# A change to a kernel

A Trainium2 kernel in raw Bass. Each change is traced through the code before it is run; then its result is given, and at the end why.

## The inputs

From the reference program:

~~~python
kernel_name = 'mk_conv_seq_d2_conv_nhwc512_r2_5fb94e'
~~~

The reference program's inputs, by name, type and shape:

~~~text
x: float32 [4, 32, 32, 256]
L0_conv_ln_g: float32 [256]
L0_conv_ln_b: float32 [256]
L0_conv_wq: float32 [256, 256]
L0_conv_bq: float32 [256]
L0_conv_wv: float32 [256, 256]
L0_conv_bv: float32 [256]
L0_conv_dw_w: float32 [256, 1, 7, 7]
L0_conv_dw_b: float32 [256]
L0_conv_pw_w: float32 [2, 256, 1, 1]
L0_conv_mq_w: float32 [256, 256]
L0_conv_mq_b: float32 [256]
L0_conv_mk_w: float32 [256, 256]
L0_conv_mk_b: float32 [256]
L0_conv_mv_w: float32 [256, 256]
L0_conv_mv_b: float32 [256]
L0_conv_mo_w: float32 [256, 256]
L0_conv_mo_b: float32 [256]
L0_conv_mlp_w: float32 [256, 256]
L0_conv_mlp_b: float32 [256]
L1_conv_w_theta: float32 [256, 32]
L1_conv_b_theta: float32 [32]
L1_conv_w_phi: float32 [256, 32]
L1_conv_b_phi: float32 [32]
L1_conv_w_g: float32 [256, 128]
L1_conv_b_g: float32 [128]
L1_conv_w_o: float32 [128, 256]
L1_conv_b_o: float32 [256]
L1_conv_sigma: float32 []
~~~

## The kernel

This version passes the check below. Parts that the changes do not touch are left out, as marked.

~~~python
from contextlib import ExitStack
import numpy as np
import concourse.bass as bass
from concourse import mybir
F32 = mybir.dt.float32
F32R = mybir.dt.float32r
I32 = mybir.dt.int32
ALU = mybir.AluOpType
ACT = mybir.ActivationFunctionType
AX = mybir.AxisListType
P = 128
B, H, W, C = 4, 32, 32, 256
HW = H * W
NT = HW // P
CB = C // P
R, KS = 2, 7
HG_, WG_ = H // R, W // R
S_ = HG_ * WG_
NH = 8
HD = C // NH
HQ = P // HD
NHG = NH // HQ
NJ = HW // C
C8, C2 = C // 8, C // 2
EPS = 1e-5
PADW = W + 2 * (KS // 2)
PLANE = 20
CROWS = HG_ + 2
UNITS = NHG * NJ
# ... lines 30 to 40 stand in the diff
    p = np.arange(P)
# ... lines 42 to 52 stand in the diff
    def __init__(self, sem, per, unit=1):
        self.sem, self.per, self.unit = sem, per, unit
    def at(self, b, n):
        assert 1 <= n <= self.per
        return (b * self.per + n) * self.unit
class Use:
    def __init__(self, tile, filled, drained, earlier):
        self.tile, self.filled, self.drained = tile, filled, drained
        self.empty, self.full, self.done = earlier, earlier + 1, earlier + 1
class Ring:
    def __init__(self, tiles, filled, drained, order):
        self.order = order
        self.uses = {key: Use(tiles[n % len(tiles)], filled[n % len(tiles)], drained[n % len(tiles)], n // len(tiles))
# ... lines 66 to 68 left out
    def use(self, *key):
        return self.uses[key]
    def opening(self, *key):
        assert self.order[self.opened] == key, (self.order[self.opened], key)
        self.opened += 1
        return self.uses[key]
def unit_of(b, s, back):
    at = UNITS * b + s - back
    return divmod(at, UNITS) if 0 <= at < UNITS * B else None
def slots():
# ... lines 79 to 85 stand in the diff
        cur, front, post, fin = b < B, n < B, 0 <= m < B, 0 <= mm < B
        if unit_of(b, s, 1):
            order += [("mxt", *unit_of(b, s, 1))]
        if s == 0:
            order += [("den", mm)] * fin + [("o", mm, cb, jp) for cb in range(2) for jp in range(2)] * fin
            order += [("znt", m, 0, kt) for kt in range(CB)] * post
            order += [("qimg", n, 0, jp) for jp in range(2)] * front
        if s == 1:
            order += [("mlp", m, 0, jp) for jp in range(2)] * post + [("qimg", n, 1, jp) for jp in range(2)] * front
        if s == 2:
            order += [("vh", b)] * cur + [("conv", n, 0)] * front + [("yt", m, 0, kt) for kt in range(CB)] * post
        if s == 3:
            order += ([("z", m, 1, jp) for jp in range(2)] + [("tp", m, 0), ("g", m, 0)]) * post
            order += [("qh", n, 0, hg) for hg in range(NHG)] * front
        if s == 4:
            order += [("znt", m, 1, kt) for kt in range(CB)] * post + [("conv", n, 1)] * front
            order += [("mlp", m, 1, jp) for jp in range(2)] * post
# ... lines 103 to 109 stand in the diff
    return order
def score_order():
    order = []
    for b, s in slots():
        for half in range(2):
            order += [("s", b, s, half)] * (b < B)
        if s == 6 and 0 <= b - 1 < B:
            order += [("s1", b - 1, lh) for lh in range(2)]
    return order
def shifted_order():
    order = []
    for b, s in slots():
        for pr in range(2):
            order += [("t", *unit_of(b, s, 2), pr)] if unit_of(b, s, 2) else []
        if s == 7 and 0 <= b - 1 < B:
            order += [("t1", b - 1, lh) for lh in range(2)]
    return order
# ... lines 127 to 132 stand in the diff
            return ctx.enter_context(nc.sbuf_tensor(name, shape, dt))
        def sem(name):
# ... lines 135 to 141 stand in the diff
        w_vh = sb("w_vh", [P, CB, C])
        mo = sb("mo", [P, CB, C])
        mlp = sb("mlp", [P, CB, C])
        w_tp = sb("w_tp", [P, CB, 4 * C8])
        w_g = sb("w_g", [P, CB, C2])
        w_o = sb("w_o", [P, C])
        bq_all = sb("bq_all", [P, 2, C])
        lng_all = sb("lng_all", [P, C])
        lnb_all = sb("lnb_all", [P, C])
        mob_all = sb("mob_all", [P, C])
        bo_all = sb("bo_all", [P, C])
        bvh_all = sb("bvh_all", [P, C])
        cols = sb("cols", [P, 3, 32])
        bq_c, bv_c = cols[:, 0, 0:2], cols[:, 0, 2:4]
        mqb_c, mkb_c = cols[:, 1, 4:6], cols[:, 1, 6:8]
        lng_c, lnb_c, dwb_c = cols[:, 0, 8:10], cols[:, 0, 10:12], cols[:, 2, 12:14]
        pw_c = cols[:, 2, 14:18]
# ... lines 159 to 165 stand in the diff
        mlpb_hl = sb("mlpb_hl", [BIAS_ROWS, C], F32R)
# ... lines 167 to 179 stand in the diff
        st1 = sb("st1", [P, NT, 6])
        mv1 = sb("mv1", [P, NT, 2])
        rs1 = sb("rs1", [P, NT])
        k_st = sb("k_st", [P, 2, HQ, NHG, S_], F32R)
        q_st = sb("q_st", [P, NH, HW], F32R)
        vh = sb("vh", [P, 2, C])
        mx = sb("mx", [P, 2, 2, HQ])
        mx_t = sb("mx_t", [P, 2, S_], F32R)
# ... lines 188 to 195 left out
        mv2 = sb("mv2", [P, NT, 2])
        rs2 = sb("rs2", [P, NT])
        zt = sb("zt", [P, CB, HW])
        prob1 = zt
        th_st = sb("th_st", [P, HW], F32R)
        ph_st = sb("ph_st", [P, S_], F32R)
# ... lines 202 to 208 stand in the diff
        tmp = prob[:].rearrange("p a h m s -> p (a h m s)")
        t_wv, t_mqp, t_mkp, t_mv, t_wqt, t_wvt = [
            tmp[:, n * 512:(n + 1) * 512].rearrange("p (t c) -> p t c", t=2) for n in range(6)]
        t_bv = tmp[:, 3072:3072 + 256].rearrange("p (t c) -> p t c", t=2)
        m32 = tmp[:, 3328:3328 + 32]
# ... lines 214 to 220 stand in the diff
            "p (q r x) -> p q r x", q=2, r=PLANE)
        cstack0 = z_all[:].rearrange("p a k j c -> p (a k j c)")[:, 0:4 * CROWS * PADW].rearrange(
            "p (k r x) -> p k r x", k=4, r=CROWS)
        ps_s = ctx.enter_context(nc.psum_tensor("ps_s", [P, 4, S_], F32))
        ps_t = ctx.enter_context(nc.psum_tensor("ps_t", [P, 4, S_], F32))
        ps_v = ctx.enter_context(nc.psum_tensor("ps_v", [P, 2, S_], F32))
        ps_d = [ctx.enter_context(nc.psum_tensor(f"ps_d{k}", [P, 2, S_], F32)) for k in range(3)]
        def ring_of(name, tiles, order):
            return Ring(tiles, [sem(f"{name}{k}_filled") for k in range(len(tiles))],
                        [sem(f"{name}{k}_drained") for k in range(len(tiles))], order)
        dense = ring_of("dense", ps_d, dense_order())
# ... lines 232 to 234 left out
        def signal(name, per, unit=1):
            return Signal(sem(name), per, unit)
        setup_pe = sem("setup_products")
        setup_dve = sem("setup_copies")
        setup_pool = sem("setup_fills")
# ... lines 240 to 242 left out
        z_in = signal("z_in", 1, 16)
        z_biased = signal("z_biased", 4)
        bias_rows_done = sem("bias_rows_done")
        ln1_stat = signal("ln1_stat", NT)
        ln1_aggr = signal("ln1_aggr", NT)
        ln1_log = signal("ln1_log", 1)
        ln1_dev = signal("ln1_dev", 1)
        ln1_scaled = signal("ln1_scaled", NT)
# ... lines 251 to 260 stand in the diff
        q_in = [signal(f"q_in{half}", 3 * NHG, 16) for half in range(2)]
        max_hi = signal("max_hi", UNITS)
        max_in = [signal(f"max_in{k}", UNITS, 16) for k in range(2)]
        den_log = signal("den_log", UNITS)
        rden_done = signal("rden_done", UNITS)
        ln2_stat = signal("ln2_stat", NT)
        ln2_aggr = signal("ln2_aggr", NT)
        ln2_log = signal("ln2_log", 2)
# ... lines 269 to 279 left out
        class Loads:
            def __init__(self, name):
                self.sem, self.pairs = sem(name), []
            def add(self, dst, src):
# ... lines 284 to 288 left out
            def start(self, sp):
                for dst, src in self.pairs:
                    sp.dma_start(dst, src).then_inc(self.sem, 16)
            def wait(self, eng):
                eng.wait_ge(self.sem, 16 * len(self.pairs))
        for_q, for_norm, for_conv, for_fused, for_rest = [
# ... lines 295 to 302 left out
        for at, name in ((0, "bq"), (2, "bv"), (4, "mq_b"), (6, "mk_b"), (8, "ln_g"), (10, "ln_b"), (12, "dw_b")):
# ... lines 304 to 335 left out
        def over_rows(row, n):
            return row[:].rearrange("p (a c) -> p a c", a=1).broadcast_to([P, n, C])
        def by_rows_of(ps):
            return ps.rearrange("p a s -> p (a s)").rearrange("p (q j) -> p j q", j=NJ)
        def unit_at(u):
            cb, hg, jp = u // 4, (u % 4) // 2, u % 2
            return hg, cb * HALF + jp * S_
        block = ctx.enter_context(nc.Block())
        @block.sync
# ... lines 345 to 352 stand in the diff
                    sp.wait_ge(out_stored.sem, out_stored.at(b - 2, 2))
                elif b == 0:
                    k = dense.use("conv", 0, 1)
                    sp.wait_ge(k.filled, k.full)
                sp.dma_start(z[b % 2], x_rows[b].rearrange("(k p j) c -> p k j c", k=2, j=NJ)).then_inc(z_in.sem, 16)
            def stack_conv(b, cb):
                for jp in range(2):
                    k = dense.use("qimg", b, cb, jp)
                    sp.wait_ge(k.drained, k.done)
                if b and cb:
                    k = dense.use("conv", b, 0)
                    sp.wait_ge(k.filled, k.full)
                elif b:
                    sp.wait_ge(k_in.sem, k_in.at(b - 1, 3))
# ... lines 367 to 371 left out
            def stack_q(b, half):
                for hg in range(NHG):
                    k = dense.use("qh", b, half, hg)
                    sp.wait_ge(k.drained, k.done)
                if b:
                    k = t_ring.use("t", b - 1, 4 * half + 3, 1)
                    sp.wait_ge(k.filled, k.full)
# ... lines 379 to 383 left out
            def stack_k(b):
                k = dense.use("kh", b)
                sp.wait_ge(k.drained, k.done)
# ... lines 387 to 389 left out
            def store(b):
                rows = out_rows[b].rearrange("(k p j) c -> p k j c", k=2, j=NJ)
                for cb in range(2):
                    for jp in range(2):
                        k = dense.use("o", b, cb, jp)
                        sp.wait_ge(k.drained, k.done)
                    sp.dma_start(rows[:, cb], z[b % 2][:, cb]).then_inc(out_stored.sem, 16)
# ... lines 397 to 419 left out
            sp.wait_ge(setup_pool, 3)
# ... lines 421 to 430 left out
            sp.wait_ge(out_stored.sem, out_stored.at(B - 1, 2))
        @block.tensor
        def _(pe):
# ... lines 434 to 444 left out
            def setup_vectors():
                for_q.wait(pe)
# ... lines 447 to 452 left out
            def setup_queries():
                for_fused.wait(pe)
# ... lines 455 to 463 left out
            def setup_values():
# ... lines 465 to 467 left out
                pe.wait_ge(setup_pool, 8)
# ... lines 469 to 471 left out
            def open_bank(ring, *key):
                k = ring.opening(*key)
                if k.empty:
                    pe.wait_ge(k.drained, k.empty)
                return k.tile
            def close_bank(ins, ring, *key):
                ins.then_inc(ring.use(*key).filled, 1)
            def read_by(ring, *key):
                k = ring.use(*key)
                pe.wait_ge(k.drained, k.done)
            def q_image(b, cb):
                for jp in range(2):
                    ps = open_bank(dense, "qimg", b, cb, jp)
                    if cb == 0:
                        pe.wait_ge(xln_ready.sem, xln_ready.at(b, (jp + 1) * NJ))
# ... lines 487 to 492 left out
            def conv(b, cb):
                ps = open_bank(dense, "conv", b, cb)
                pe.wait_ge(conv_in[cb].sem, conv_in[cb].at(b, 4))
                for hi in range(2):
                    for dx in range(KS):
                        for k in range(4):
                            ins = pe.matmul(
                                ps[32 * k:32 * k + 32, 0, :], conv_w[:, cb * 4 + k, hi, dx, :],
                                conv_tile(b, cb)[:, k, 2 * hi:2 * hi + HG_, dx:dx + 2 * WG_ - 1:2],
                                start=hi == 0 and dx == 0, stop=hi == 1 and dx == KS - 1)
                close_bank(ins, dense, "conv", b, cb)
            def offsets(b):
# ... lines 505 to 513 stand in the diff
                    ps = open_bank(dense, "qh", b, half, hg)
                    for kt in range(2):
# ... lines 516 to 534 stand in the diff
                                        start=st == 0, stop=st == 1)
                close_bank(ins, dense, "kh", b)
            def value_rows(b):
                ps = open_bank(dense, "vh", b)
                for rb in range(2):
                    for st in range(2):
                        ins = pe.matmul(ps[:, rb, :], samp[:, st, rb * P:(rb + 1) * P], w_vh[:, st, :],
                                        start=st == 0, stop=st == 1)
                close_bank(ins, dense, "vh", b)
            def scores(b, u, half):
# ... lines 545 to 547 left out
                if u % 4 == 0 and half == 0:
                    pe.wait_ge(q_in[u // 4].sem, q_in[u // 4].at(b, 3 * NHG))
# ... lines 550 to 665 left out
            def mix1(b):
# ... lines 667 to 669 left out
                for mt in range(2):
                    for q in range(4):
                        rows = prob1[:, mt].rearrange("p (cb j q r) -> p q cb j r", cb=2, q=4, j=NJ)[:, q]
# ... lines 673 to 686 left out
            def slot(b, s):
# ... lines 688 to 742 left out
                if s == 4 and post:
                    mlp_rows(m, 1)
                if s == 5 and post:
# ... lines 746 to 753 stand in the diff
                        keys(n)
                if s == 7:
                    if b == 0:
                        for_rest.wait(pe)
# ... lines 758 to 765 left out
            setup_queries()
            pe.wait_ge(setup_pool, 7)
            conv(0, 0)
# ... lines 769 to 780 stand in the diff
            pe.wait_ge(bias_rows_done, 5)
            for b, s in slots():
                slot(b, s)
        def await_bank(eng, ring, *key):
            k = ring.use(*key)
            eng.wait_ge(k.filled, k.full)
            return k.tile
        def drain(ins, ring, *key):
            ins.then_inc(ring.use(*key).drained, 1)
        @block.scalar
        def _(act):
# ... lines 792 to 796 left out
            def row_deviation(b):
                with_exp()
                act.wait_ge(ln1_aggr.sem, ln1_aggr.at(b, NT))
                act.activation(rs1[:], mv1[:, :, 1], ACT.Ln, bias=eps[:]).then_inc(ln1_log.sem, 1)
                act.wait_ge(ln1_log.sem, ln1_log.at(b, 1))
                act.activation(rs1[:], rs1[:], ACT.Exp, scale=-0.5).then_inc(ln1_dev.sem, 1)
            def residual_deviation(b, cb):
                with_exp()
                rows = slice(cb * NJ, (cb + 1) * NJ)
                act.wait_ge(ln2_aggr.sem, ln2_aggr.at(b, (cb + 1) * NJ))
                act.activation(rs2[:, rows], mv2[:, rows, 1], ACT.Ln, bias=eps[:]).then_inc(ln2_log.sem, 1)
                act.wait_ge(ln2_log.sem, ln2_log.at(b, cb + 1))
                act.activation(rs2[:, rows], rs2[:, rows], ACT.Exp, scale=-0.5).then_inc(ln2_dev.sem, 1)
            def conv_gelu(b, cb):
                tables[0] = "gelu"
                if cb == 0:
                    k = dense.use("conv", b, cb)
                    act.wait_ge(k.drained, k.done)
                    act.activation(gel[:, cb, :], gel[:, cb, :], ACT.Gelu).then_inc(conv_done.sem, 1)
                else:
                    ps = await_bank(act, dense, "conv", b, cb)
                    drain(act.activation(gel[:, cb, :], ps[:, 0, :], ACT.Gelu, bias=dwb_c[:, cb:cb + 1]),
                          dense, "conv", b, cb)
# ... lines 820 to 827 stand in the diff
                elif b:
                    act.wait_ge(q_in[1].sem, q_in[1].at(b - 1, 3 * NHG))
                for hg in range(NHG):
# ... lines 831 to 850 stand in the diff
                    ins = act.activation(k_parts[:, 0, hg, :], ps[:, hg, :], ACT.Identity, bias=bkh_c[:, hg:hg + 1])
                ins.then_inc(k_hi_done.sem, 1)
            def max_out(b, u):
                ps = await_bank(act, dense, "mxt", b, u)
# ... lines 855 to 857 left out
                act.activation(mx_t[0:HQ, u % 2, :], ps[0:HQ, 0, :], ACT.Copy).then_inc(max_hi.sem, 1)
            def exps(b, u, pr):
                with_exp()
                await_bank(act, t_ring, "t", b, u, pr)
                if pr == 0 and UNITS * b + u >= 2:
                    await_bank(act, v_ring, "v", *divmod(UNITS * b + u - 2, UNITS))
                drain(act.activation(prob[:, u % 2, 2 * pr:2 * pr + 2].rearrange("p h m s -> p (h m) s"), ps_t[:],
                                     ACT.Exp), t_ring, "t", b, u, pr)
            def denominators(b, u):
                with_exp()
                await_bank(act, v_ring, "v", b, u)
# ... lines 869 to 873 left out
                act.activation(rden[:], rden[:], ACT.Exp, scale=-1.0).then_inc(rden_done.sem, 1)
            def norm_turned(b, cb):
                for kt in range(CB):
                    ps = await_bank(act, dense, "znt", b, cb, kt)
                    drain(act.activation(zt[:, kt, cb * HALF:(cb + 1) * HALF], ps[:].rearrange("p a s -> p (a s)"),
                                         ACT.Identity, bias=lnb_c[:, kt:kt + 1], scale=lng_c[:, kt:kt + 1]),
                          dense, "znt", b, cb, kt)
            def mlp_gelu(b, cb):
                tables[0] = "gelu"
                for jp in range(2):
                    ps = await_bank(act, dense, "mlp", b, cb, jp)
                    drain(act.activation(mid[:, 2 * jp:2 * jp + 2, :], ps[:], ACT.Gelu), dense, "mlp", b, cb, jp)
            def output_turned(b, cb):
                for kt in range(CB):
                    ps = await_bank(act, dense, "yt", b, cb, kt)
                    drain(act.activation(
                        zt[:, kt, cb * HALF:(cb + 1) * HALF].rearrange("p (q j) -> p q j", j=NJ),
                        ps[:].rearrange("p a (c q) -> p q (a c)", c=2), ACT.Copy), dense, "yt", b, cb, kt)
            def theta_hi(b, lh):
                ps = await_bank(act, dense, "tp", b, lh)
                act.activation(th_st[0:3 * C8, lh * HALF:(lh + 1) * HALF].rearrange("p (j q) -> p j q", j=NJ),
                               by_rows_of(ps[0:3 * C8]), ACT.Identity, bias=bth_c[0:3 * C8]).then_inc(th_hi.sem, 1)
            def max_out1(b):
                ps = await_bank(act, dense, "mxt1", b)
                if b:
                    act.wait_ge(max1_in.sem, max1_in.at(b - 1, 2))
                act.activation(mx1_t[:, 0, :], ps[0:4, 0, :], ACT.Copy).then_inc(max1_hi.sem, 1)
            def exps1(b, lh):
                with_exp()
                await_bank(act, t_ring, "t1", b, lh)
                drain(act.activation(prob1[:, :, lh * HALF:(lh + 1) * HALF],
                                     ps_t[:].rearrange("p (m a) s -> p m (a s)", m=2), ACT.Exp), t_ring, "t1", b, lh)
            def slot(b, s):
# ... lines 907 to 916 left out
                if s == 0 and post:
                    norm_turned(m, 0)
                if s == 1 and post:
# ... lines 920 to 927 stand in the diff
                    max_out1(m)
                if s == 7 and n + 1 < B:
                    row_deviation(n + 1)
# ... lines 931 to 943 left out
                    conv_gelu(n, 1)
                if s == 4 and post:
# ... lines 946 to 955 stand in the diff
                    exps1(m, 1)
                if s == 7 and cur:
                    residual_deviation(b, 0)
            act.wait_ge(setup_pool, 1)
            row_deviation(0)
            conv_gelu(0, 0)
            conv_gelu(0, 1)
# ... lines 963 to 972 stand in the diff
            for b, s in slots():
                slot(b, s)
        @block.vector
        def _(dve):
# ... lines 977 to 982 left out
            def setup_orders():
                for_conv.wait(dve)
# ... lines 985 to 993 left out
            def setup_queries():
                for_fused.wait(dve)
# ... lines 996 to 1003 left out
                dve.tensor_tensor(bqh_c, ps_v[:, 1, 0:2], mqb_c, ALU.add).then_inc(setup_dve, 1)
                dve.tensor_tensor(bkh_c, ps_v[:, 1, 2:4], mkb_c, ALU.add).then_inc(setup_dve, 1)
            def setup_values():
# ... lines 1007 to 1011 left out
                dve.tensor_tensor(bvh_all[:], ps_s[:, 2, :], mvb_all[:], ALU.add).then_inc(setup_dve, 1)
            def bias_row_parts():
                for_norm.wait(dve)
                dve.wait_ge(bias_rows_done, 2)
                lo = BIAS_ROWS - 1
                dve.tensor_copy(mlpb_hl[0:1], mlpb_all[0:1]).then_inc(bias_rows_done, 1)
                dve.tensor_copy(mlpb_hl[lo:lo + 1], mlpb_all[lo:lo + 1]).then_inc(bias_rows_done, 1)
                dve.wait_ge(bias_rows_done, 4)
                dve.tensor_tensor(mlpb_hl[lo:lo + 1], mlpb_all[lo:lo + 1], mlpb_hl[lo:lo + 1].bitcast(F32),
                                  ALU.subtract).then_inc(bias_rows_done, 1)
            def row_stats(b):
                dve.wait_ge(xa_in.sem, xa_in.at(b, 1))
                for t in range(NT):
                    dve.bn_stats(st1[:, t, :], xa[:, t, :]).then_inc(ln1_stat.sem, 1)
                dve.wait_ge(ln1_stat.sem, ln1_stat.at(b, NT))
                for t in range(NT):
                    dve.bn_aggr(mv1[:, t, :], st1[:, t, :]).then_inc(ln1_aggr.sem, 1)
            def row_norm(b, tiles):
                if b and 0 in tiles:
                    for hg in range(NHG):
                        await_bank(dve, dense, "qh", b - 1, 1, hg)
                if 0 in tiles:
                    dve.wait_ge(ln1_aggr.sem, ln1_aggr.at(b, NT))
                for t in tiles:
                    dve.scalar_tensor_tensor(xln[:, t, :], xa[:, t, :], mv1[:, t, 0:1], lng_all[:], ALU.subtract,
                                             ALU.mult).then_inc(ln1_scaled.sem, 1)
                dve.wait_ge(ln1_dev.sem, ln1_dev.at(b, 1))
                for t in tiles:
                    dve.wait_ge(ln1_scaled.sem, ln1_scaled.at(b, t + 1))
                    dve.scalar_tensor_tensor(xln[:, t, :], xln[:, t, :], rs1[:, t:t + 1], lnb_all[:], ALU.mult,
                                             ALU.add).then_inc(xln_ready.sem, 1)
            def q_image(b, cb):
# ... lines 1044 to 1049 left out
                for jp in range(2):
                    ps = await_bank(dve, dense, "qimg", b, cb, jp)
                    drain(dve.tensor_tensor(
# ... lines 1053 to 1055 left out
            def query_lo(b, half):
                for hg in range(NHG):
                    ps = await_bank(dve, dense, "qh", b, half, hg)
                    dve.wait_ge(q_hi_done.sem, q_hi_done.at(b, 2 * half + hg + 1))
                    drain(dve.scalar_tensor_tensor(q_parts[:, 1, hg, :], ps[:].rearrange("p a s -> p (a s)"),
                                                   bqh_c[:, hg:hg + 1], q_parts[:, 0, hg, :].bitcast(F32),
                                                   ALU.add, ALU.subtract), dense, "qh", b, half, hg)
            def conv_out(b, cb):
                ps = await_bank(dve, dense, "conv", b, cb)
                drain(dve.tensor_scalar(gel[:, cb, :], ps[:, 0, :], dwb_c[:, cb:cb + 1], None, ALU.add),
# ... lines 1066 to 1082 stand in the diff
                for hg in range(NHG):
                    ins = dve.scalar_tensor_tensor(k_parts[:, 1, hg, :], ps[:, hg, :], bkh_c[:, hg:hg + 1],
                                                   k_parts[:, 0, hg, :].bitcast(F32), ALU.add, ALU.subtract)
                drain(ins, dense, "kh", b)
            def value_rows(b):
                ps = await_bank(dve, dense, "vh", b)
                drain(dve.tensor_tensor(vh[:], ps[:], over_rows(bvh_all, 2), ALU.add), dense, "vh", b)
            def maxima(b, u, half):
                await_bank(dve, s_ring, "s", b, u, half)
                if half == 0 and UNITS * b + u >= 2:
                    await_bank(dve, dense, "mxt", *divmod(UNITS * b + u - 2, UNITS))
                drain(dve.tensor_reduce(mx[:, u % 2, half, :], ps_s[:], AX.X, ALU.max), s_ring, "s", b, u, half)
            def maxima_lo(b, u):
                ps = await_bank(dve, dense, "mxt", b, u)
                dve.wait_ge(max_hi.sem, max_hi.at(b, u + 1))
                drain(dve.tensor_tensor(mx_t[32:32 + HQ, u % 2, :], ps[0:HQ, 0, :], mx_t[0:HQ, u % 2, :].bitcast(F32),
                                        ALU.subtract), dense, "mxt", b, u)
            def normalise(b, u):
                hg, c0 = unit_at(u)
                dve.wait_ge(rden_done.sem, rden_done.at(b, u + 1))
                drain(dve.tensor_tensor(att[:, hg, c0:c0 + S_], ps_v[:, 0, :], rden[:], ALU.mult), v_ring, "v", b, u)
            def residual(b, cb):
                if cb == 0:
                    dve.wait_ge(z_biased.sem, z_biased.at(b, 4))
                for jp in range(2):
                    ps = await_bank(dve, dense, "z", b, cb, jp)
                    part = z[b % 2][:, cb, 2 * jp:2 * jp + 2, :]
                    drain(dve.tensor_tensor(part, ps[:], part, ALU.add), dense, "z", b, cb, jp)
# ... lines 1111 to 1120 left out
            def residual_norm(b, cb):
# ... lines 1122 to 1126 left out
                for j in range(NJ):
                    n = cb * NJ + j
                    dve.tensor_scalar(zn[:, j, :], z[b % 2][:, cb, j, :], mv2[:, n, 0:1], rs2[:, n:n + 1],
                                      ALU.subtract, ALU.mult).then_inc(zn_done.sem, 1)
            def outputs(b, cb):
                for jp in range(2):
# ... lines 1133 to 1135 left out
                    dve.tensor_tensor(part, part, mid[:, 2 * jp:2 * jp + 2, :], ALU.add).then_inc(y_done.sem, 1)
# ... lines 1137 to 1141 left out
            def theta_phi(b, lh):
                ps = await_bank(dve, dense, "tp", b, lh)
# ... lines 1144 to 1146 left out
                dve.scalar_tensor_tensor(part, by_rows_of(ps[mid_rows]), bth_c[mid_rows], part.bitcast(F32), ALU.add,
                                         ALU.subtract).then_inc(th_lo.sem, 1)
                drain(pooled(ps[3 * C8:4 * C8], ph_pool[:, lh * P:(lh + 1) * P]), dense, "tp", b, lh)
            def g_rows(b, lh):
                ps = await_bank(dve, dense, "g", b, lh)
                drain(pooled(ps[:], g_pool[:, lh * P:(lh + 1) * P]), dense, "g", b, lh)
            def phi_parts(b):
# ... lines 1154 to 1156 left out
                bias = bph_c[2 * C8:3 * C8]
                for row in range(3):
                    dve.tensor_scalar(ph_st[row * C8:(row + 1) * C8], ph_pool, bias, None,
                                      ALU.add).then_inc(ph_step.sem, 1)
                dve.wait_ge(ph_step.sem, ph_step.at(b, 3))
                lo = ph_st[2 * C8:3 * C8]
                dve.scalar_tensor_tensor(lo, ph_pool, bias, lo.bitcast(F32), ALU.add,
                                         ALU.subtract).then_inc(ph_step.sem, 1)
            def g_biased(b):
# ... lines 1166 to 1168 left out
                dve.tensor_scalar(g_pool[:], g_pool[:], bg_c, None, ALU.add).then_inc(g_bias.sem, 1)
            def maxima1(b, lh):
                await_bank(dve, s_ring, "s1", b, lh)
                drain(dve.tensor_reduce(mx1[:, lh, :], ps_s[:], AX.X, ALU.max), s_ring, "s1", b, lh)
            def maxima1_lo(b):
                ps = await_bank(dve, dense, "mxt1", b)
                dve.wait_ge(max1_hi.sem, max1_hi.at(b, 1))
                drain(dve.tensor_tensor(mx1_t[:, 1, :], ps[0:4, 0, :], mx1_t[:, 0, :].bitcast(F32), ALU.subtract),
                      dense, "mxt1", b)
            def g_projected(b):
                ps = await_bank(dve, dense, "gwo", b)
                drain(dve.tensor_tensor(gwo[:], ps[:], over_rows(bo_all, 2), ALU.add), dense, "gwo", b)
            def result(b):
                ps = await_bank(dve, dense, "den", b)
                drain(dve.transpose(rden1[:], ps[:, 0, :]), dense, "den", b)
                k = dense.use("den", b)
                dve.wait_ge(k.drained, k.done)
                dve.reciprocal(rd1[:], rden1[:, 0:S_:32]).then_inc(rd1_step.sem, 1)
                dve.wait_ge(rd1_step.sem, rd1_step.at(b, 1))
                dve.tensor_scalar(rd1[:], rd1[:], sigma[:], None, ALU.mult).then_inc(rd1_step.sem, 1)
                dve.wait_ge(rd1_step.sem, rd1_step.at(b, 2))
                for cb in range(2):
                    for jp in range(2):
                        ps = await_bank(dve, dense, "o", b, cb, jp)
# ... lines 1193 to 1197 left out
                        drain(ins, dense, "o", b, cb, jp)
            def slot(b, s):
# ... lines 1200 to 1217 left out
                if s == 0 and front:
                    row_norm(n, range(NJ, NT))
                if s == 2 and cur:
                    value_rows(b)
                if s == 2 and front:
                    conv_out(n, 0)
# ... lines 1224 to 1229 stand in the diff
                    g_rows(m, 1)
                    g_biased(m)
                if s == 7 and post:
                    maxima1_lo(m)
                if s == 7 and n + 1 < B:
# ... lines 1235 to 1248 left out
                    query_lo(n, 0)
                if s == 3 and post:
                    residual_norm(m, 1)
# ... lines 1252 to 1258 stand in the diff
                if s == 6 and front:
                    key_lo(n)
                if s == 7 and cur:
                    if b == 0:
                        for_rest.wait(dve)
                    residual(b, 0)
                if s == 7 and n + 1 < B:
                    row_norm(n + 1, range(NJ))
            row_stats(0)
            for_norm.wait(dve)
            row_norm(0, range(NT))
            setup_orders()
            dve.wait_ge(setup_pool, 4)
            q_image(0, 0)
            setup_columns()
            dve.wait_ge(setup_pool, 5)
# ... lines 1275 to 1277 left out
            dve.wait_ge(setup_dve, D_QUERY)
            conv_out(0, 0)
            query_lo(0, 0)
# ... lines 1281 to 1287 stand in the diff
            row_norm(1, range(NJ))
            for b, s in slots():
                slot(b, s)
        @block.gpsimd
        def _(pool):
            def bias_rows(b):
                pool.wait_ge(z_in.sem, z_in.at(b, 1))
                for half in range(2):
                    for jp in range(2):
                        part = z[b % 2][:, half, 2 * jp:2 * jp + 2, :]
                        pool.tensor_tensor(part, part, over_rows(mob_all, 2), ALU.add).then_inc(z_biased.sem, 1)
            def max_row(b, u):
                hg, c0 = unit_at(u)
                for part in range(2):
# ... lines 1302 to 1306 left out
                    pool.dma_start(q_st[96 + part:97 + part, hg * HQ:(hg + 1) * HQ, c0:c0 + S_].bitcast(F32),
                                   mx_t[32 * part:32 * part + HQ, u % 2, :].bitcast(F32)).then_inc(max_in[u % 2].sem, 16)
            def max_row1(b):
                for part in range(2):
                    if part == 0:
                        pool.wait_ge(max1_hi.sem, max1_hi.at(b, 1))
                    else:
                        k = dense.use("mxt1", b)
# ... lines 1315 to 1324 stand in the diff
                    bias_rows(b)
            pool.memset(eps[:], EPS).then_inc(setup_pool, 1)
            pool.memset(dw_g[:], 0.0).then_inc(setup_pool, 1)
            pool.memset(vec_rows[:], 0.0).then_inc(setup_pool, 1)
            pool.memset(qpad[:], 0.0).then_inc(setup_pool, 1)
            pool.memset(qpad0, 0.0).then_inc(setup_pool, 1)
            pool.memset(ones[:], 1.0).then_inc(setup_pool, 1)
            for_conv.wait(pool)
            for_q.wait(pool)
            pool.tensor_tensor(
                conv_w[:].rearrange("p k h x c -> p (k h x) c"),
                dw_g[:].rearrange("p k h (x a) -> p (k h x) a", a=1).broadcast_to([P, 8 * 2 * KS, 32]),
                m32.rearrange("p (a c) -> p a c", a=1).broadcast_to([P, 8 * 2 * KS, 32]),
# ... lines 1338 to 1346 stand in the diff
_INS = ['x', 'L0_conv_ln_g', 'L0_conv_ln_b', 'L0_conv_wq', 'L0_conv_bq', 'L0_conv_wv', 'L0_conv_bv', 'L0_conv_dw_w',
        'L0_conv_dw_b', 'L0_conv_pw_w', 'L0_conv_mq_w', 'L0_conv_mq_b', 'L0_conv_mk_w', 'L0_conv_mk_b',
        'L0_conv_mv_w', 'L0_conv_mv_b', 'L0_conv_mo_w', 'L0_conv_mo_b', 'L0_conv_mlp_w', 'L0_conv_mlp_b',
# ... lines 1350 to 1368 left out
~~~

## The check

Each version is built for the chip and then run in the instruction-level simulator with its race detector on. The run must end, and the outputs must be finite and agree with the reference within bounds. A version can fail by a data race, a semaphore race, a deadlock, NaN or inf, wrong values, a read of memory that it has not written, or a refusal by the build. The simulator fills memory that was never written with NaN and refuses most reads of bytes that still belong to an earlier tile.

## Change 1, to the kernel above

~~~diff
--- before.py
+++ after.py
@@ -30,11 +30,10 @@
 HALF = HW // 2
 N_ROWS = 21
 BIAS_ROWS = 33
+ROUND = float(2 ** 23)
 K_ID = 0
 K_REF = K_ID + P
-K_XP = K_REF + 2 * S_
-K_YP = K_XP + 1
-K_M32 = K_YP + NT
+K_M32 = K_REF + 4
 K_N = K_M32 + 32
 def shape_constants():
     k = np.zeros((P, K_N), np.float32)
@@ -42,11 +41,9 @@
     k[:, K_ID:K_ID + P] = np.eye(P)
     ref_x = (np.arange(WG_, dtype=np.float32) + np.float32(0.5)) * np.float32(2.0 / WG_) - np.float32(1.0)
     ref_y = (np.arange(HG_, dtype=np.float32) + np.float32(0.5)) * np.float32(2.0 / HG_) - np.float32(1.0)
-    k[:, K_REF:K_REF + S_] = np.repeat(ref_x, HG_)[None]
-    k[:, K_REF + S_:K_REF + 2 * S_] = np.tile(ref_y, WG_)[None]
-    k[:, K_XP] = -(p % W)
-    for t in range(NT):
-        k[:, K_YP + t] = -((P // W) * t + p // W)
+    for st in range(2):
+        k[:, K_REF + 2 * st] = ref_x[(st * P + p) // HG_]
+        k[:, K_REF + 2 * st + 1] = ref_y[(st * P + p) % HG_]
     k[:, K_M32:K_M32 + 32] = (p[:, None] % 32 == np.arange(32)[None])
     return k
 class Signal:
@@ -79,7 +76,7 @@
     return [(b, s) for b in range(B + 1) for s in range(UNITS)] + [(B + 1, 0)]
 def dense_order():
     order = [("qimg", 0, cb, jp) for cb in range(CB) for jp in range(2)] + [("conv", 0, cb) for cb in range(CB)]
-    order += [("qh", 0, 0, hg) for hg in range(NHG)] + [("off", 0), ("samp", 0), ("kh", 0)]
+    order += [("qh", 0, 0, hg) for hg in range(NHG)] + [("off", 0), ("kh", 0)]
     order += [("qh", 0, 1, hg) for hg in range(NHG)]
     for b, s in slots():
         n, m, mm = b + 1, b - 1, b - 2
@@ -103,7 +100,7 @@
         if s == 5:
             order += [("off", n)] * front + [("yt", m, 1, kt) for kt in range(CB)] * post
         if s == 6:
-            order += [("tp", m, 1), ("g", m, 1)] * post + [("samp", n), ("kh", n)] * front
+            order += [("tp", m, 1), ("g", m, 1)] * post + [("kh", n)] * front
         if s == 7:
             order += [("mxt1", m)] * post + [("qh", n, 1, hg) for hg in range(NHG)] * front + [("gwo", m)] * post
             order += [("z", b, 0, jp) for jp in range(2)] * cur
@@ -127,6 +124,7 @@
 def build(nc, a, out):
     x_rows = a["x"].rearrange("b h w c -> b (h w) c")
     out_rows = out.rearrange("b h w c -> b (h w) c")
+    row_pairs = a["x"].rearrange("b (h k) w c -> (b h) (k w c)", k=2).rearrange("n (m c) -> (n m) c", c=2 * C)
     ctx = ExitStack()
     with ctx:
         def sb(name, shape, dt=F32):
@@ -135,7 +133,7 @@
             return ctx.enter_context(nc.semaphore(name))
         consts = sb("consts", [P, K_M32])
         ident = consts[:, K_ID:K_ID + P]
-        refs = consts[:, K_REF:K_REF + 2 * S_]
+        refs = consts[:, K_REF:K_REF + 4]
         wq = sb("wq", [P, CB, C])
         w_qh = sb("w_qh", [P, CB, C])
         w_kh = sb("w_kh", [P, CB, C])
@@ -159,7 +157,6 @@
         bth_c, bph_c, bg_c = cols[:, 0, 18:19], cols[:, 0, 19:20], cols[:, 0, 20:21]
         sigma = sb("sigma", [P, 1])
         bqh_c, bkh_c = cols[:, 0, 22:24], cols[:, 0, 24:26]
-        pw_all = sb("pw_all", [P, CB, 2, P])
         conv_w = sb("conv_w", [P, 8, 2, KS, 32])
         ones = sb("ones", [P, 32])
         eps = sb("eps", [P, 1])
@@ -167,13 +164,18 @@
         ones_r = sb("ones_r", [BIAS_ROWS, P], F32R)
         xa = sb("xa", [P, NT, C])
         xln = sb("xln", [P, NT, C])
-        hat = sb("hat", [P, NT, S_])
+        corners = sb("corners", [P, 2, 2, 2 * C])
         qpad = sb("qpad", [P, 2, PLANE, PADW])
         cstack = sb("cstack", [P, 4, CROWS, PADW])
         gel = sb("gel", [P, CB, S_])
-        pos = gel
         samp = gel
-        hat_x = sb("hat_x", [P, S_])
+        pos = sb("pos", [P, 4])
+        base = sb("base", [P, 4])
+        rows = sb("rows", [P, 2])
+        row_of = sb("row_of", [P, 2, 2], I32)
+        ramps = sb("ramps", [P, 2, 4])
+        falling = sb("falling", [P, 8])
+        corner_w = sb("corner_w", [P, 2, 2, 2])
         q_parts = sb("q_parts", [P, 2, NHG, HALF], F32R)
         k_parts = cstack[:].rearrange("p k r x -> p (k r x)")[:, 0:2 * NHG * S_].rearrange(
             "p (a g s) -> p a g s", a=2, g=NHG).bitcast(F32R)
@@ -202,7 +204,7 @@
         ph_pool = mx_t[2 * C8:3 * C8, 0, :].bitcast(F32)
         g_pool = sb("g_pool", [P, S_])
         gwo = sb("gwo", [P, 2, C])
-        rden1 = hat_x
+        rden1 = sb("rden1", [P, S_])
         rd1 = sb("rd1", [P, NT])
         mx1 = sb("mx1", [P, 2, 4])
         mx1_t = mx_t[96:96 + 4]
@@ -214,7 +216,7 @@
         t_mq = zt[:, 0, 0:512].rearrange("p (t c) -> p t c", t=2)
         t_mk = zt[:, 0, 512:1024].rearrange("p (t c) -> p t c", t=2)
         mvb_all = zt[:, 1, 0:C]
-        mlpb_all = hat_x
+        mlpb_all = rden1
         vec_rows = zt[0:N_ROWS, 1, C:C + 3 * P].rearrange("p (n c) -> p n c", n=3)
         dw_g = zt[:, 1, 640:640 + 16 * KS].rearrange("p (k h x) -> p k h x", k=8, h=2)
         qpad0 = att[:].rearrange("p g s -> p (g s)")[:, 0:2 * PLANE * PADW].rearrange(
@@ -251,10 +253,11 @@
         xln_ready = signal("xln_ready", NT)
         conv_in = [signal(f"conv_in{cb}", 4, 16) for cb in range(CB)]
         conv_done = signal("conv_gelu", 1)
-        pos_step = signal("pos_step", 3)
-        hat_dist = signal("hat_dist", 1 + NT)
-        hat_relu = signal("hat_relu", 2)
-        hat_done = signal("hat_done", 1)
+        pos_step = signal("pos_step", 7)
+        row_done = signal("row_done", 2)
+        ramp_step = signal("ramp_step", 6)
+        corners_in = [signal(f"corners_in{st}", 2, 16) for st in range(2)]
+        samp_step = signal("samp_step", 8)
         k_hi_done = signal("k_hi_done", 1)
         k_in = signal("k_in", 3, 16)
         q_hi_done = signal("q_hi_done", 2 * NHG)
@@ -345,8 +348,7 @@
         def _(sp):
             def load_a(b):
                 if b:
-                    k = dense.use("samp", b - 1)
-                    sp.wait_ge(k.filled, k.full)
+                    sp.wait_ge(xln_ready.sem, xln_ready.at(b - 1, NT))
                 sp.dma_start(xa[:], x_rows[b].rearrange("(t p) c -> p t c", p=P)).then_inc(xa_in.sem, 16)
             def load_z(b):
                 if b >= 2:
@@ -505,9 +507,10 @@
                 ps = open_bank(dense, "off", b)
                 pe.wait_ge(conv_done.sem, conv_done.at(b, 1))
                 read_by(dense, "conv", b, 1)
-                for o in range(2):
+                for st in range(2):
                     for kt in range(CB):
-                        ins = pe.matmul(ps[:, o, :], pw_all[:, kt, o, :], gel[:, kt, :], start=kt == 0, stop=kt == 1)
+                        ins = pe.matmul(ps[:, 0, 2 * st:2 * st + 2], gel[:, kt, st * P:(st + 1) * P], pw_c[:, kt:4:2],
+                                        start=kt == 0, stop=kt == 1)
                 close_bank(ins, dense, "off", b)
             def queries(b, half):
                 for hg in range(NHG):
@@ -516,19 +519,9 @@
                         ins = pe.matmul(ps[:].rearrange("p a s -> p (a s)"), w_qh[:, kt, hg * P:(hg + 1) * P],
                                         xln[:, kt:NT:2, half * P:(half + 1) * P], start=kt == 0, stop=kt == 1)
                     close_bank(ins, dense, "qh", b, half, hg)
-            def sample(b, st):
-                if st == 0:
-                    open_bank(dense, "samp", b)
-                    pe.wait_ge(hat_done.sem, hat_done.at(b, 1))
-                ps = dense.use("samp", b).tile
-                for t in range(NT):
-                    ins = pe.matmul(ps[:, st, :], hat[:, t, st * P:(st + 1) * P], xa[:, t, :],
-                                    start=t == 0, stop=t == NT - 1)
-                if st == 1:
-                    close_bank(ins, dense, "samp", b)
             def keys(b):
                 ps = open_bank(dense, "kh", b)
-                read_by(dense, "samp", b)
+                pe.wait_ge(samp_step.sem, samp_step.at(b, 8))
                 for hg in range(NHG):
                     for st in range(2):
                         ins = pe.matmul(ps[:, hg, :], w_kh[:, st, hg * P:(hg + 1) * P], samp[:, st, :],
@@ -746,8 +739,6 @@
                     turn_output(m, 1)
                 if s == 6:
                     for st in range(2):
-                        if front:
-                            sample(n, st)
                         if post:
                             scores1(m, st)
                     if front:
@@ -769,12 +760,9 @@
             conv(0, 1)
             pe.wait_ge(setup_dve, D_QUERY)
             queries(0, 0)
-            pe.wait_ge(setup_pool, 9)
             offsets(0)
             setup_values()
             pe.wait_ge(setup_dve, D_ALL)
-            sample(0, 0)
-            sample(0, 1)
             keys(0)
             queries(0, 1)
             pe.wait_ge(minus_rows, 2)
@@ -820,8 +808,7 @@
             def offset_tanh(b):
                 tables[0] = "gelu"
                 ps = await_bank(act, dense, "off", b)
-                drain(act.activation(pos[:].rearrange("p a s -> p (a s)"), ps[:].rearrange("p a s -> p (a s)"),
-                                     ACT.Tanh), dense, "off", b)
+                drain(act.activation(pos[:], ps[:, 0, 0:4], ACT.Tanh), dense, "off", b)
             def query_hi(b, half):
                 if half:
                     act.wait_ge(q_in[0].sem, q_in[0].at(b, 3 * NHG))
@@ -831,20 +818,6 @@
                     ps = await_bank(act, dense, "qh", b, half, hg)
                     act.activation(q_parts[:, 0, hg, :], ps[:].rearrange("p a s -> p (a s)"),
                                    ACT.Identity, bias=bqh_c[:, hg:hg + 1]).then_inc(q_hi_done.sem, 1)
-            def hat_distances(b):
-                act.wait_ge(pos_step.sem, pos_step.at(b, 3))
-                act.activation(hat_x[:], pos[:, 1, :], ACT.Abs, bias=consts[:, K_XP:K_XP + 1]).then_inc(hat_dist.sem, 1)
-                for t in range(NT):
-                    act.activation(hat[:, t, :], pos[:, 0, :], ACT.Abs,
-                                   bias=consts[:, K_YP + t:K_YP + t + 1]).then_inc(hat_dist.sem, 1)
-            def hat_ramps(b):
-                act.wait_ge(hat_dist.sem, hat_dist.at(b, 1))
-                act.activation(hat_x[:], hat_x[:], ACT.Relu, bias=1.0, scale=-1.0).then_inc(hat_relu.sem, 1)
-                act.wait_ge(hat_dist.sem, hat_dist.at(b, 1 + NT))
-                act.activation(hat[:], hat[:], ACT.Relu, bias=1.0, scale=-1.0).then_inc(hat_relu.sem, 1)
-            def sampled(b):
-                ps = await_bank(act, dense, "samp", b)
-                drain(act.activation(samp[:], ps[:], ACT.Copy), dense, "samp", b)
             def key_hi(b):
                 ps = await_bank(act, dense, "kh", b)
                 for hg in range(NHG):
@@ -920,8 +893,6 @@
                     mlp_gelu(m, 0)
                 if s == 4 and post:
                     norm_turned(m, 1)
-                if s == 5 and front:
-                    hat_distances(n)
                 if s == 6 and post:
                     theta_hi(m, 1)
                 if s == 7 and post:
@@ -946,10 +917,7 @@
                     mlp_gelu(m, 1)
                 if s == 5 and post:
                     output_turned(m, 1)
-                if s == 5 and front:
-                    hat_ramps(n)
                 if s == 6 and front:
-                    sampled(n)
                     key_hi(n)
                 if s == 7 and post:
                     exps1(m, 0)
@@ -963,10 +931,6 @@
             act.wait_ge(setup_dve, D_QUERY)
             query_hi(0, 0)
             offset_tanh(0)
-            for_q.wait(act)
-            hat_distances(0)
-            hat_ramps(0)
-            sampled(0)
             key_hi(0)
             query_hi(0, 1)
             row_deviation(1)
@@ -1066,17 +1030,57 @@
                       dense, "conv", b, cb)
             def positions(b):
                 k = dense.use("off", b)
-                flat = pos[:].rearrange("p a s -> p (a s)")
                 dve.wait_ge(k.drained, k.done)
-                dve.tensor_tensor(flat, flat, refs, ALU.add).then_inc(pos_step.sem, 1)
+                dve.tensor_tensor(pos[:], pos[:], refs, ALU.add).then_inc(pos_step.sem, 1)
                 dve.wait_ge(pos_step.sem, pos_step.at(b, 1))
-                dve.tensor_scalar(flat, flat, 1.0, float(H // R) / 2.0, ALU.add, ALU.mult).then_inc(pos_step.sem, 1)
+                dve.tensor_scalar(pos[:], pos[:], 1.0, float(H // R) / 2.0, ALU.add, ALU.mult).then_inc(pos_step.sem, 1)
                 dve.wait_ge(pos_step.sem, pos_step.at(b, 2))
-                dve.tensor_scalar(flat, flat, 1.0, 0.5 * (W - 1), ALU.add, ALU.mult).then_inc(pos_step.sem, 1)
-            def hats(b):
-                dve.wait_ge(hat_relu.sem, hat_relu.at(b, 2))
-                dve.tensor_tensor(hat[:], hat[:], hat_x[:].rearrange("p (a s) -> p a s", a=1).broadcast_to([P, NT, S_]),
-                                  ALU.mult).then_inc(hat_done.sem, 1)
+                dve.tensor_scalar(pos[:], pos[:], 1.0, 0.5 * (W - 1), ALU.add, ALU.mult).then_inc(pos_step.sem, 1)
+                dve.wait_ge(pos_step.sem, pos_step.at(b, 3))
+                dve.tensor_scalar(base[:], pos[:], -0.5, 0.0, ALU.add, ALU.max).then_inc(pos_step.sem, 1)
+                dve.wait_ge(pos_step.sem, pos_step.at(b, 4))
+                dve.tensor_scalar(base[:], base[:], float(W - 2), ROUND, ALU.min, ALU.add).then_inc(pos_step.sem, 1)
+                dve.wait_ge(pos_step.sem, pos_step.at(b, 5))
+                dve.tensor_scalar(base[:], base[:], ROUND, None, ALU.subtract).then_inc(pos_step.sem, 1)
+                dve.wait_ge(pos_step.sem, pos_step.at(b, 6))
+                dve.scalar_tensor_tensor(rows[:], base[:, 0:4:2], float(W), base[:, 1:4:2], ALU.mult,
+                                         ALU.add).then_inc(pos_step.sem, 1)
+                dve.wait_ge(pos_step.sem, pos_step.at(b, 7))
+                for below in range(2):
+                    dve.tensor_scalar(row_of[:, below, :], rows[:], float(b * HW + below * W), float(C), ALU.add,
+                                      ALU.mult).then_inc(row_done.sem, 1)
+            def corner_weights(b):
+                dve.tensor_tensor(ramps[:, 0, :], pos[:], base[:], ALU.subtract).then_inc(ramp_step.sem, 1)
+                dve.scalar_tensor_tensor(ramps[:, 1, :], base[:], 1.0, pos[:], ALU.add, ALU.subtract
+                                         ).then_inc(ramp_step.sem, 1)
+                dve.wait_ge(ramp_step.sem, ramp_step.at(b, 2))
+                flat = ramps[:].rearrange("p c k -> p (c k)")
+                dve.tensor_scalar(falling[:], flat, -1.0, 1.0, ALU.mult, ALU.add).then_inc(ramp_step.sem, 1)
+                dve.wait_ge(ramp_step.sem, ramp_step.at(b, 3))
+                dve.scalar_tensor_tensor(falling[:], flat, 1.0, falling[:], ALU.add, ALU.min).then_inc(ramp_step.sem, 1)
+                dve.wait_ge(ramp_step.sem, ramp_step.at(b, 4))
+                dve.tensor_scalar(flat, falling[:], 0.0, None, ALU.max).then_inc(ramp_step.sem, 1)
+                dve.wait_ge(ramp_step.sem, ramp_step.at(b, 5))
+                by_axis = ramps[:].rearrange("p c (s o) -> p o c s", o=2)
+                down = by_axis[:, 0].rearrange("p (c a) s -> p c a s", a=1).broadcast_to([P, 2, 2, 2])
+                across = by_axis[:, 1].rearrange("p (a c) s -> p a c s", a=1).broadcast_to([P, 2, 2, 2])
+                dve.tensor_tensor(corner_w[:], down, across, ALU.mult).then_inc(ramp_step.sem, 1)
+            def sampled(b):
+                for st in range(2):
+                    dve.wait_ge(corners_in[st].sem, corners_in[st].at(b, 2))
+                    if st == 0:
+                        dve.wait_ge(ramp_step.sem, ramp_step.at(b, 6))
+                    for n in range(4):
+                        below, right = divmod(n, 2)
+                        corner = corners[:, st, below, right * C:(right + 1) * C]
+                        weight = corner_w[:, below, right, st:st + 1]
+                        if n == 0:
+                            ins = dve.tensor_scalar(samp[:, st, :], corner, weight, None, ALU.mult)
+                        else:
+                            dve.wait_ge(samp_step.sem, samp_step.at(b, 4 * st + n))
+                            ins = dve.scalar_tensor_tensor(samp[:, st, :], corner, weight, samp[:, st, :], ALU.mult,
+                                                           ALU.add)
+                        ins.then_inc(samp_step.sem, 1)
             def key_lo(b):
                 ps = await_bank(dve, dense, "kh", b)
                 dve.wait_ge(k_hi_done.sem, k_hi_done.at(b, 1))
@@ -1224,6 +1228,8 @@
                 if s == 3 and post:
                     residual(m, 1)
                     theta_phi(m, 0)
+                if s == 6 and front:
+                    sampled(n)
                 if s == 6 and post:
                     theta_phi(m, 1)
                     phi_parts(m)
@@ -1252,7 +1258,7 @@
                 if s == 4 and post:
                     outputs(m, 1)
                 if s == 5 and front:
-                    hats(n)
+                    corner_weights(n)
                 if s == 6 and post:
                     maxima1(m, 0)
                     maxima1(m, 1)
@@ -1281,7 +1287,8 @@
             positions(0)
             setup_values()
             dve.wait_ge(setup_dve, D_ALL)
-            hats(0)
+            corner_weights(0)
+            sampled(0)
             key_lo(0)
             query_lo(0, 1)
             row_stats(1)
@@ -1315,10 +1322,23 @@
                         pool.wait_ge(k.drained, k.done)
                     pool.dma_start(th_st[96 + part:97 + part, :].bitcast(F32),
                                    mx1_t[:, part, :].bitcast(F32)).then_inc(max1_in.sem, 16)
+            def gather(b):
+                if b:
+                    pool.wait_ge(samp_step.sem, samp_step.at(b - 1, 8))
+                for st in range(2):
+                    for below in range(2):
+                        if st == 0:
+                            pool.wait_ge(row_done.sem, row_done.at(b, below + 1))
+                        pool.indirect_dma_start(
+                            corners[:, st, below, :], None, row_pairs,
+                            bass.IndirectOffsetOnAxis(ap=row_of[:, below, st:st + 1], axis=1)
+                        ).then_inc(corners_in[st].sem, 16)
             def slot(b, s):
-                m = b - 1
+                n, m = b + 1, b - 1
                 if unit_of(b, s, 1):
                     max_row(*unit_of(b, s, 1))
+                if s == 5 and n < B:
+                    gather(n)
                 if s == 7 and 0 <= m < B:
                     max_row1(m)
                 if s == 4 and b < B:
@@ -1338,9 +1358,7 @@
                 ALU.mult).then_inc(setup_pool, 1)
             pool.wait_ge(setup_dve, D_COLS)
             pool.tensor_copy(t_bv, bv_c.rearrange("p (t a) -> p t a", a=1).broadcast_to([P, 2, P])).then_inc(setup_pool, 1)
-            pool.tensor_copy(pw_all[:].rearrange("p t o c -> p o t c"),
-                             pw_c.rearrange("p (o t a) -> p o t a", o=2, a=1).broadcast_to([P, 2, CB, P])
-                             ).then_inc(setup_pool, 1)
+            gather(0)
             for_rest.wait(pool)
             for b, s in slots():
                 slot(b, s)
~~~

### Trace

1. Hunks in order.
- Constants: `K_XP`/`K_YP` go; `refs` becomes 4 columns; `ROUND` = 2^23.
- `dense_order`: both `samp` uses go.
- `row_pairs`: a view of x.
- SBUF: `pw_all`, `hat`, `hat_x` go. `corners` [P,2,2,512], `pos`, `base`, `rows`, `row_of` (I32), `ramps`, `falling`, `corner_w` and a real `rden1` come; `mlpb_all` moves to `rden1`.
- Signals: `pos_step` 7, `row_done` 2, `ramp_step` 6, `corners_in` 2×16, `samp_step` 8.
- SP: `load_a` waits on `xln_ready`.
- PE: `offsets` swaps operands; `sample` goes; `keys` waits on `samp_step`.
- ACT: `offset_tanh` covers 4 columns; hat work and `sampled` go.
- DVE: `positions` extended; `corner_weights` and `sampled` added.
- Pool: the `pw_all` fill goes; `gather` comes.

2. Space. `hat` was 8 × 256 × 4 = 8192 bytes, and `corners` is 2 × 2 × 512 × 4 = 8192. `pw_all` frees 2048 and `consts` about 2 KiB; the small tiles add a few hundred bytes. The total falls.

3. Offsets. `pw_c` was read as `(o t a)`, column 2o+kt; `pw_c[:, kt:4:2]` gives columns kt and kt+2, so o = 0, 1. The stationary operand `gel[:, kt, st*P:(st+1)*P]` is 128×128, the moving one 128×2, the output 128×2. Does the second `start` in one bank spoil the first group? The Trainium skill's PSUM page says `first_mm` clears bits and not data; group st=0 has finished both kt steps before st=1 starts, so its sums stand. `ps[:, 0, 0:4]` is fully written before ACT reads it.

4. Removed wait `setup_pool, 9`. It covered `pw_all`; `pw_c` now goes straight to PE. PE passes `pe.wait_ge(setup_dve, D_QUERY)` before `queries(0, 0)` and `offsets(0)`, and DVE runs `setup_columns()` before the query fusion, so the columns exist. Pool increments still count eps, dw_g, vec_rows, qpad, qpad0, ones, conv_w, t_bv = 8, which serves the remaining waits of 7 and 8.

5. Coordinates. The old code used `pos[:, 0]` against `K_YP` (row), with `np.repeat(ref_x, HG_)`, i.e. ref_x[s//16]; the new column 2·st holds the same for s = st·128+p. Column 2·st+1 is ref_y[s%16], the x distance. `rows` = base[0::2]·32 + base[1::2] agrees with that.

6. Rounding. `base` = max(pos−0.5, 0), then min 30 and + 2^23, where fp32 spacing is 1, so it lands on an integer; the subtraction is exact. At pos = 3.0, 2.5 rounds to 2, and weights 0 and 1 fall on 2 and 3. At pos = 4.0, 3.5 rounds to 4, with weights 1 and 0. At pos = −0.7, base 0 has weight 0.3 and corner 1 has max(0, −0.7) = 0. At pos = 100, both are 0. That reproduces the old hats, including their zeros outside.

7. Weight layout. `ramps[:,0]` = pos−base and `ramps[:,1]` = base+1−pos; min(1+d, 1−d), then max 0. `by_axis` is `p o c s`; `down` varies over dim 1 and `across` over dim 2, giving corner_w[below, right, st], as `sampled` indexes it. Every dependent op waits on its predecessor: ramp_step 2, 3, 4, 5, then 6 in `sampled`.

8. Gather addresses. `row_pairs` is (64·32) × 512 = 2048×512, contiguous. Axis 1 has unit stride, so indices are element offsets, which explains the multiplication by `float(C)`. Largest: (3·1024 + 30·32 + 30 + 32)·256 = 4094·256 = 1,048,064; plus 512 is 1,048,576 = 4·1024·256, exactly the end. All are below 2^24, so fp32 is exact before the I32 write. Since base_x ≤ 30, a pair never crosses an image row. The Trainium skill does not say how the offset axis scales; the printed arithmetic is consistent with the unit reading.

9. Gather ordering. `row_of` is written by two ops, `row_done` 1 and 2; the st=0 trips wait for `at(b, 1)` and `at(b, 2)`, and st=1 follows both. Can `positions(1)` overwrite `row_of` under a running gather? DVE has passed `corners_in[st].at(0, 2)` = 32 for both st in `sampled(0)`. Can gather(1) overwrite `corners` while they are read? `samp_step.at(0, 8)` = 8 stops it. The DMA page warns against a partial count with two DMAs on one semaphore; the wait is for the full (2b+2)·16, and the next pair cannot start earlier.

10. `pos` on the next image. ACT's `offset_tanh(n)` needs off filled, which needs `conv_done`, which needs DVE's `conv_out(n, 0)`. That follows `sampled(n−1)`, which waited for `ramp_step` 6 and so for every `pos` read. The overwrite is ordered.

11. `samp` = `gel`. DVE writes it after `positions` waited for off's drain, hence after PE's reads and ACT's gelu writes. The accumulating trips wait at 4·st+n: 1, 2, 3, then 5, 6, 7. PE waits for 8. The next writes of `gel[:, 0]`, by DVE's `conv_out`, and of `gel[:, 1]`, by ACT's `conv_gelu`, both await a filled conv bank, which PE fills after `keys` and `value_rows`, its last read of `samp`.

12. `load_a`. With `sample` gone, xa readers are bn_stats and the first normalising op. The second op waits on `ln1_scaled` t+1 before raising `xln_ready`, so eight increments mean all xa reads ended.

13. Ring and deadlock. The start is now qh, qh, off, kh, qh, qh at positions 6–11; PE opens them in that order. At s=6, mxt, tp, g, kh: kh now reuses mxt's bank. Removing an entry only moves the reused entry earlier. Does gather stall Pool in a cycle? At s=5 it waits on `positions(n)`, fed by PE `offsets` and ACT tanh of that slot; `max_row` for unit 4 has gone out before it. DVE's `sampled` at s=6 waits only for that gather, and `phi_parts`, which PE's `scores1` needs, comes after it without feeding back. At startup `gather(0)` follows t_bv, the last fill PE needs. The calls of `positions` and `maxima_lo` in the slots are left out.

14. `rden1`/`mlpb_all`. DVE reads the bias row during setup and first writes `rden1` in `result`, at slots two images on. Both are 256 columns wide. The name `rows` is a local in the other printed functions; left-out lines cannot be checked for it.

15. Weighing. No fault appears in printed lines. The riskiest access is the indirect read through `row_of` with `axis=1`; `row_done.at(b, below + 1)` orders it and the bound of step 8 keeps it inside x. The residual doubt is how the builder takes that axis and the unseen slot lines. The forecast is a pass.

Verdict before the run: it passes the check (chance of passing: 77 in 100).

### Result

The version passed the check. It also gave the right result on a Trainium2 chip.

## Why change 1 passed

A near version deadlocked:

~~~text
DeadlockException: Deadlock detected!
simulate(): machine quiescent with 29 timeline(s) still parked — deadlock:
  core 0 I-167: parked on SemWait { wait: SyncWait { sync_type: semaphore, id: 104, ant_name: Some("dense1_drained"), wait_mode: sem_ge_imm, wait_value: Some(10), wait_reg: None }, receive_overhead_ns: 0 }
  core 0 I-3190: parked on SemWait { wait: SyncWait { sync_type: semaphore, id: 100, ant_name: Some("dense0_filled"), wait_mode: sem_ge_imm, wait_value: Some(10), wait_reg: None }, receive_overhead_ns: 4 }
[cut]
~~~

From that version to this one:

~~~diff
--- before.py
+++ after.py
@@ -254,5 +254,5 @@
         conv_in = [signal(f"conv_in{cb}", 4, 16) for cb in range(CB)]
         conv_done = signal("conv_gelu", 1)
-        pos_step = signal("pos_step", 8)
+        pos_step = signal("pos_step", 7)
         row_done = signal("row_done", 2)
         ramp_step = signal("ramp_step", 6)
~~~

The `Signal` constant must equal the increments made per image, because `at` returns `(b * self.per + n) * self.unit`. `positions` makes seven: three on `pos`, three on `base`, one on `rows`. The line `pos_step = signal("pos_step", 7)` agrees. After image 0 the semaphore holds 7. Image 1's first operation makes it 8, and `pos_step.at(1, 1)` is 8.

The near version differs only in `signal("pos_step", 8)`. Image 0 still works, since `at(0, 7)` is 7. For image 1, `at(1, 1)` is 9 while the count stops at 8. The operation that would raise it stands behind that wait on the same in-order queue, so DVE parks in `positions(1)`.

`row_done` then never reaches 3, so Pool's `gather(1)` parks as well. DVE's later bank drains stop, so PE halts at a wait for one of them. The printed waits, `dense1_drained` at 10 and `dense0_filled` at 10, are likely victims of this; the printed part names no `pos_step` wait. The rule comes from the code: increments per image must equal `per`.

The rounding, weights, gather bound and reuse of `corners` also hold, as the pass and the correct chip result agree.

The trace in hindsight. The forecast was right, but the count that the near version breaks went unchecked. Step 1 lists "`pos_step` 7" and steps 6 and 9 treat `positions` without matching its seven increments to that constant; `ramp_step` (6) and `samp_step` (8) were followed.

Steps 8 and 9 carried the verdict on the gather, and 4094·256 + 512 = 1,048,576 recounts correctly. Step 2 is false in "a few hundred bytes": `pos`, `base`, `rows`, `row_of`, `ramps`, `falling` and `corner_w` hold 152 bytes per partition; the total still falls.

Steps 4, 13 and 14 rested partly on left-out lines, and step 8 on a reading of `axis=1`. The pass and the correct chip result settle those doubts for this version.

To carry over. When a change adds or removes operations that raise a per-image semaphore, count the increments in one image against the declared period, then compute the first wait of the second image, because the first image can pass with too large a period.
